# A change to a kernel

A Trainium2 kernel in raw Bass. Each change is traced through the code before it is run; then its result is given, and at the end why.

## The inputs

From the reference program:

~~~python
kernel_name = 'mk_seq_postln_d1_jaxref_r4_1df04d'
~~~

The reference program's inputs, by name, type and shape:

~~~text
L0_attn_hidden: float32 [8, 2048, 256]
L0_attn_Wk: float32 [256, 256]
L0_attn_Wv: float32 [256, 256]
L0_attn_Wr: float32 [256, 256]
L0_attn_Wo: float32 [256, 256]
L0_attn_time_decay: float32 [256]
L0_attn_time_first: float32 [256]
L0_attn_time_mix_key: float32 [256]
L0_attn_time_mix_value: float32 [256]
L0_attn_time_mix_receptance: float32 [256]
L0_ffn_ln1_g: float32 [256]
L0_ffn_ln1_b: float32 [256]
L0_ffn_w1: float32 [1024, 256]
L0_ffn_b1: float32 [1024]
L0_ffn_ln2_g: float32 [1024]
L0_ffn_ln2_b: float32 [1024]
L0_ffn_w2: float32 [256, 1024]
L0_ffn_b2: float32 [256]
~~~

## The kernel

This version passes the check below.

~~~python
from contextlib import ExitStack
import numpy as np
import concourse.bass as bass
from concourse import mybir
F32 = mybir.dt.float32
BF16 = mybir.dt.bfloat16
F16 = mybir.dt.float16
ALU = mybir.AluOpType
ACT = mybir.ActivationFunctionType
AX = mybir.AxisListType
P = 128
TOK = 512
Q = TOK // P
EPS = 1e-5
KEEPS = 4
NO_MAX = -1e38
def build(nc, x_in, x_by_channel, Wk, Wv, Wr, Wo, time_decay, time_first, mix_k, mix_v, mix_r,
          ln1_g, ln1_b, w1, b1, ln2_g, ln2_b, w2, b2, out):
    B, T, H = x_in.shape
    F = w1.shape[1]
    KC = H // P
    FC = F // P
    JT = T // TOK
    NT = B * JT
    assert H == KC * P and KC == 2 and F == FC * P and T == JT * TOK and Q == 4 and JT == 4
    x_rows = x_in.rearrange("b (j q p) h -> (b j) p q h", q=Q, p=P)
    x_cols = x_by_channel.rearrange("b (c p) t -> p b c t", p=P)
    out_rows = out.rearrange("b (j q p) h -> (b j) p q h", q=Q, p=P)
    with ExitStack() as ctx:
        def sb(name, shape, dtype=F32):
            return ctx.enter_context(nc.sbuf_tensor(name, shape, dtype))
        def ps(name, shape):
            return ctx.enter_context(nc.psum_tensor(name, shape, F32))
        def sem(name):
            return ctx.enter_context(nc.semaphore(name))
        ident = sb("ident", [P, P])
        ones = sb("ones", [P, P])
        wkvr = sb("wkvr", [P, 3, KC, H])
        wo = sb("wo", [P, KC, H])
        w1_tern = sb("w1_tern", [P, KC, F], BF16)
        w2_hi = sb("w2_hi", [P, FC, H + 1], BF16)
        w2_lo = sb("w2_lo", [P, FC, H], F16)
        tcol = sb("tcol", [P, 5, KC])
        ntd = sb("ntd", [P, KC])
        td = sb("td", [P, KC])
        htf = sb("htf", [P, KC])
        omix = sb("omix", [P, 3, KC])
        lncol = sb("lncol", [P, 2, KC])
        fcol = sb("fcol", [P, 3, FC])
        wabs = sb("wabs", [P, 2])
        wmean = sb("wmean", [P, 2])
        wscale = sb("wscale", [P, 2])
        const_row = sb("const_row", [P, H])
        init = sb("init", [P, 4])
        nhalf = sb("nhalf", [P, Q])
        x_tok = sb("x_tok", [P, 4, Q, H])
        xT = sb("xT", [P, JT, KC, TOK + 1])
        keep = sb("keep", [P, KEEPS, TOK])
        mixed = sb("mixed", [P, 3, KC, TOK])
        hist = sb("hist", [P, KC, 4, TOK + 1])
        dlt = sb("dlt", [P, KC, TOK])
        e1 = sb("e1", [P, KC, TOK])
        e2 = sb("e2", [P, KC, TOK])
        m2 = sb("m2", [P, KC, TOK])
        beta = sb("beta", [P, KC, TOK])
        val = sb("val", [P, KC, TOK])
        tr = sb("tr", [P, KC, TOK])
        rwkv = sb("rwkv", [P, KC, TOK])
        hn = sb("hn", [P, Q, H])
        x1c = sb("x1c", [P, 4, Q, H])
        hT = sb("hT", [P, KC, TOK])
        hT_hi = sb("hT_hi", [P, KC, TOK], BF16)
        hT_lo = sb("hT_lo", [P, KC, TOK], F16)
        u = sb("u", [P, FC, TOK])
        u_hi = sb("u_hi", [P, FC, TOK], BF16)
        u_lo = sb("u_lo", [P, FC, TOK], F16)
        usq = sb("usq", [P, FC, TOK])
        proj = sb("proj", [P, Q, H + 1])
        sq_tok = sb("sq_tok", [P, Q])
        z_tok = sb("z_tok", [P, Q, H])
        bn1 = sb("bn1", [P, Q, 6])
        mv1 = sb("mv1", [P, Q, 2])
        rs1 = sb("rs1", [P, 6, Q])
        rs2 = sb("rs2", [P, 8, Q])
        bn3 = sb("bn3", [P, Q, 6])
        mv3 = sb("mv3", [P, Q, 2])
        rs3 = sb("rs3", [P, 4, Q])
        kvr_ps = ps("kvr_ps", [P, 3, 512])
        up_ps = ps("up_ps", [P, 2, 512])
        row_ps = ps("row_ps", [P, 2, 512])
        sum_ps = ps("sum_ps", [P, 512])
        ld_w = sem("ld_w"); ld_wkvr = sem("ld_wkvr"); ld_ffn = sem("ld_ffn"); ld_w12 = sem("ld_w12"); ld_xT = [sem(f"ld_xT{b}") for b in range(4)]; ld_x = [sem(f"ld_x{b}") for b in range(4)]
        st_out = sem("st_out")
        s_passed = sem("s_passed"); s_ones = sem("s_ones"); s_ident = sem("s_ident"); s_init = sem("s_init"); s_half = sem("s_half")
        w_cols = sem("w_cols"); w_ntd = sem("w_ntd"); s_zero = sem("s_zero")
        w_abs = sem("w_abs"); w_sum = sem("w_sum"); w_mean = sem("w_mean"); w_inv = sem("w_inv")
        wo_done = sem("wo_done"); w1_cut = sem("w1_cut"); w1_done = sem("w1_done")
        w2_cut = sem("w2_cut"); w2_tern_done = sem("w2_tern_done"); w2_scaled = sem("w2_scaled")
        bias_done = sem("bias_done"); w2_ones = sem("w2_ones"); rows_ready = sem("rows_ready")
        mean_done = sem("mean_done"); const_done = sem("const_done"); w2_centred = sem("w2_centred")
        w2_hi_done = sem("w2_hi_done"); w2_done = sem("w2_done")
        xt_first = sem("xt_first"); v_done = sem("v_done"); split_hi = sem("split_hi"); split_done = sem("split_done")
        folded = sem("folded"); sums_ready = sem("sums_ready"); sums_done = sem("sums_done")
        kept = sem("kept"); mix_done = sem("mix_done")
        k_ready = sem("k_ready"); v_ready = sem("v_ready"); r_ready = sem("r_ready"); carried = sem("carried")
        mx_done = sem("mx_done"); dlt_done = sem("dlt_done")
        m_done = sem("m_done"); e_done = sem("e_done"); den_done = sem("den_done")
        ln_done = sem("ln_done"); barg_done = sem("barg_done"); garg_done = sem("garg_done")
        beta_done = sem("beta_done"); obeta_done = sem("obeta_done"); bv_done = sem("bv_done")
        avg_done = sem("avg_done"); wdf_done = sem("wdf_done"); gam_done = sem("gam_done")
        tr_done = sem("tr_done"); g1_done = sem("g1_done"); o1_done = sem("o1_done")
        rwkv_done = sem("rwkv_done")
        att_ready = sem("att_ready"); y_done = sem("y_done"); bn1_done = sem("bn1_done")
        mv1_done = sem("mv1_done"); rs1_step = sem("rs1_step"); rs1_fine = sem("rs1_fine"); rs1_done = sem("rs1_done")
        x1_done = sem("x1_done"); hn_done = sem("hn_done"); x1c_done = sem("x1c_done")
        ht_ready = sem("ht_ready"); ht_evac = sem("ht_evac")
        up_ready = sem("up_ready"); hi_done = sem("hi_done"); lo_a_done = sem("lo_a_done"); lo_b_done = sem("lo_b_done"); u_done = sem("u_done"); usq_done = sem("usq_done")
        down_ready = sem("down_ready"); proj_done = sem("proj_done")
        rs2_step = sem("rs2_step"); rs2_done = sem("rs2_done")
        z_done = sem("z_done"); bn3_done = sem("bn3_done"); mv3_done = sem("mv3_done")
        rs3_step = sem("rs3_step"); rs3_done = sem("rs3_done"); fin_done = sem("fin_done")
        obeta, bv, wdf = m2, e1, e2
        flat_u, flat_usq = (a[:].rearrange("p c t -> p (c t)") for a in (u, usq))
        w1_raw, w1_pos = flat_u[:, 0:FC * H], flat_u[:, FC * H:2 * FC * H]
        w2_raw, w2_pos = flat_usq[:, 0:FC * H], flat_usq[:, FC * H:2 * FC * H]
        w2_tern, w2_full = (a[:].rearrange("p c t -> p (c t)").bitcast(F32).rearrange("p (c h) -> p c h", c=FC)
                            for a in (u_lo, u_hi))
        mean_row = z_tok[:, 0, :]
        bias_rows = x1c[:, 3].rearrange("p q h -> p (q h)").rearrange("p (c m) -> p c m", c=FC)
        def here(i):
            return not isinstance(i, int) or 0 <= i < NT
        def later(i):
            return not isinstance(i, int) or i > 0
        def rounds(i, j, each):
            return (i - j) // JT * each + each if isinstance(i, int) else (i - j) * (each // JT) + each
        def steps(run, eng):
            for i in range(JT):
                run(i, i)
            with eng.Fori(1, B - 1) as b:
                for j in range(JT):
                    run(b * JT + j, j)
            for i in range(NT - JT, NT + 4):
                run(i, i % JT)
        block = ctx.enter_context(nc.Block())
        def settled(eng):
            eng.sem_inc(s_passed, 1)
        @block.sync
        def _(sp):
            def load_rows(i, j):
                sp.dma_start(x_tok[:, j], x_rows[i]).then_inc(ld_x[j], 16)
            def load_cols(j, b):
                for c in range(KC):
                    if j == 0:
                        sp.dma_start(xT[:, 0, c, 1:TOK + 1], x_cols[:, b, c, 0:TOK]).then_inc(ld_xT[0], 16)
                    else:
                        sp.dma_start(xT[:, j, c, :], x_cols[:, b, c, j * TOK - 1:(j + 1) * TOK]).then_inc(ld_xT[j], 16)
            for n, vec in enumerate((time_decay, time_first, mix_k, mix_v, mix_r)):
                sp.dma_start(tcol[:, n, :], vec).then_inc(ld_w, 16)
            load_cols(0, 0)
            for n, w in enumerate((Wk, Wv, Wr)):
                sp.dma_start(wkvr[:, n], w.rearrange("(c p) n -> p c n", p=P)).then_inc(ld_wkvr, 16)
            sp.dma_start(w1_raw.rearrange("p (c f) -> p c f", c=KC), w1.rearrange("(c p) n -> p c n", p=P)).then_inc(ld_w12, 16)
            sp.dma_start(w2_raw.rearrange("p (c h) -> p c h", c=FC), w2.rearrange("(c p) n -> p c n", p=P)).then_inc(ld_w12, 16)
            load_cols(1, 0)
            load_rows(0, 0)
            sp.dma_start(wo[:], Wo.rearrange("(c p) n -> p c n", p=P)).then_inc(ld_ffn, 16)
            for n, vec in enumerate((ln1_g, ln1_b)):
                sp.dma_start(lncol[:, n, :], vec).then_inc(ld_ffn, 16)
            for n, vec in enumerate((b1, ln2_g, ln2_b)):
                sp.dma_start(fcol[:, n, :], vec).then_inc(ld_ffn, 16)
            sp.dma_start(const_row[:], b2.partition_broadcast(P)).then_inc(ld_ffn, 16)
            load_rows(1, 1)
            for j in range(2, JT):
                load_cols(j, 0)
                load_rows(j, j)
            def step(i, j, b):
                if i is not None and here(i + 3):
                    sp.wait_ge(x1_done, i)
                    settled(sp)
                    sp.wait_ge(mix_done, 6 * i)
                    settled(sp)
                    load_rows(i + 3, (j + 3) % JT)
                    load_cols((j + 3) % JT, b if j == 0 else b + 1)
                if here(i - 4):
                    sp.wait_ge(fin_done, i - 3)
                    settled(sp)
                    sp.dma_start(out_rows[i - 4], z_tok[:]).then_inc(st_out, 16)
            for i in range(1, JT):
                step(i, i, 0)
            with sp.Fori(1, B - 1) as b:
                for j in range(JT):
                    step(b * JT + j, j, b)
            for i in range(NT - JT, NT + 4):
                step(i, i % JT, i // JT)
            sp.wait_ge(st_out, 16 * NT)
        @block.tensor
        def _(pe):
            def kvr(i):
                to_k, to_v, to_r = (0, dlt_done, k_ready), (1, v_done, v_ready), (2, tr_done, r_ready)
                for h in range(KC):
                    n = KC * i + h
                    for w, used, ready in ((to_k, to_v, to_r), (to_v, to_k, to_r))[h]:
                        if h == 0:
                            pe.wait_ge(mix_done, 6 * i + 2 * (w + 1))
                        if later(n):
                            pe.wait_ge(used, n)
                        for c in range(KC):
                            m = pe.matmul(kvr_ps[:, w, :], wkvr[:, w, c, h * P:(h + 1) * P],
                                          mixed[:, w, c, :], start=(c == 0), stop=(c == KC - 1))
                        m.then_inc(ready, 1)
            def turn_h(i):
                pe.wait_ge(hn_done, i + 1)
                if later(i):
                    pe.wait_ge(u_done, FC * i)
                for c in range(KC):
                    for q in range(Q):
                        m = pe.transpose(up_ps[:, c, q * P:(q + 1) * P], hn[:, q, c * P:(c + 1) * P], ident[:])
                    m.then_inc(ht_ready, 1)
            def att(i):
                pe.wait_ge(rwkv_done, KC * (i + 1))
                if later(i - 2):
                    pe.wait_ge(proj_done, Q * (i - 2))
                for g in range(2):
                    for q in range(2):
                        t = slice((2 * g + q) * P, (2 * g + q + 1) * P)
                        for c in range(KC):
                            m = pe.matmul(row_ps[:, g, q * H:(q + 1) * H], rwkv[:, c, t], wo[:, c, :],
                                          start=(c == 0), stop=(c == KC - 1))
                    m.then_inc(att_ready, 1)
            def sums(i):
                pe.wait_ge(folded, 3 * i + 3)
                if later(i):
                    pe.wait_ge(sums_done, i)
                for q in range(Q):
                    m = pe.matmul(sum_ps[:, q:q + 1], usq[:, 0, q * P:(q + 1) * P], ones[:, 0:1],
                                  start=True, stop=True)
                m.then_inc(sums_ready, 1)
            def up(i, between):
                pe.wait_ge(split_done, KC * (i + 1))
                for f in range(FC):
                    if f == 2 and between:
                        sums(i - 1)
                    if f >= 2:
                        pe.wait_ge(u_done, FC * i + f - 1)
                    k = 0
                    for part in (hT_hi, hT_lo):
                        for c in range(KC):
                            m = pe.matmul(up_ps[:, f % 2, :], w1_tern[:, c, f * P:(f + 1) * P], part[:, c, :],
                                          start=(k == 0), stop=(k == 3))
                            k += 1
                    m.then_inc(up_ready, 1)
            def down(i):
                if here(i + 2):
                    pe.wait_ge(y_done, 2 * (i + 3))
                for q in range(Q):
                    t = slice(q * P, (q + 1) * P)
                    if q >= 2 or not here(i + 2):
                        pe.wait_ge(proj_done, Q * i + q - 1)
                    for f in range(FC):
                        if q == 0 and f == 0:
                            pe.wait_ge(lo_a_done, i + 1)
                        if q == 0 and f == FC // 2:
                            pe.wait_ge(lo_b_done, i + 1)
                        pe.matmul(row_ps[:, q % 2, 0:H + 1], u_hi[:, f, t], w2_hi[:, f, :],
                                  start=(f == 0), stop=False)
                        pe.matmul(row_ps[:, q % 2, 0:H], u_hi[:, f, t], w2_lo[:, f, :],
                                  start=False, stop=False)
                        m = pe.matmul(row_ps[:, q % 2, 0:H + 1], u_lo[:, f, t], w2_hi[:, f, :],
                                      start=False, stop=(f == FC - 1))
                    m.then_inc(down_ready, 1)
            def weight_sums():
                pe.wait_ge(s_ones, 1)
                pe.wait_ge(w_abs, 2)
                pe.matmul(sum_ps[:, 0:2], ones[:], wabs[:], start=True, stop=True).then_inc(w_sum, 1)
            def weight_rows():
                pe.wait_ge(w_mean, 1)
                pe.wait_ge(w2_tern_done, 1)
                pe.wait_ge(bias_done, 1)
                pe.wait_ge(w2_scaled, 1)
                for f in range(FC):
                    pe.matmul(sum_ps[:, 0:H], bias_rows[:, f, :], w2_tern[:, f, :],
                              start=(f == 0), stop=(f == FC - 1))
                for f in range(FC):
                    m = pe.matmul(sum_ps[:, H:2 * H], ones[:], w2_full[:, f, :],
                                  start=(f == 0), stop=(f == FC - 1))
                m.then_inc(rows_ready, 1)
            def step(i, j):
                if here(i):
                    kvr(i)
                if isinstance(i, int) and i == 0:
                    weight_sums()
                if here(i - 2):
                    if isinstance(i, int) and i == 2:
                        pe.wait_ge(s_ident, 1)
                    turn_h(i - 2)
                if here(i - 1):
                    if isinstance(i, int) and i == 1:
                        pe.wait_ge(wo_done, 1)
                    att(i - 1)
                if isinstance(i, int) and i == 2:
                    weight_rows()
                    pe.wait_ge(w1_done, 1)
                if here(i - 2):
                    up(i - 2, here(i - 3))
                if here(i - 3):
                    if isinstance(i, int) and i == 3:
                        pe.wait_ge(mean_done, 1)
                        pe.wait_ge(w2_ones, 1)
                        pe.wait_ge(w2_done, 1)
                    down(i - 3)
                if here(i - 3) and not here(i - 2):
                    sums(i - 3)
            pe.wait_ge(ld_wkvr, 48)
            steps(step, pe)
        @block.scalar
        def _(act):
            def wkv_weights(i, h):
                n = KC * i + h
                act.wait_ge(v_ready, n + 1)
                if later(i):
                    act.wait_ge(rwkv_done, n - 1)
                act.activation(val[:, h, :], kvr_ps[:, 1, :], ACT.Copy).then_inc(v_done, 1)
                act.wait_ge(r_ready, n + 1)
                act.activation(tr[:, h, :], kvr_ps[:, 2, :], ACT.Tanh, scale=0.5).then_inc(tr_done, 1)
                act.wait_ge(m_done, 2 * n + 1)
                act.activation(e1[:, h, :], e1[:, h, :], ACT.Exp, bias=td[:, h:h + 1], scale=-1.0).then_inc(e_done, 1)
                act.wait_ge(m_done, 2 * n + 2)
                act.activation(e2[:, h, :], m2[:, h, :], ACT.Exp, bias=ntd[:, h:h + 1]).then_inc(e_done, 1)
            def split_u(i, part):
                f = slice(part * FC // 2, (part + 1) * FC // 2)
                if later(i):
                    act.wait_ge(down_ready, Q * i)
                act.wait_ge(u_done, FC * (i + 1))
                act.activation(u_hi[:, f, :], u[:, f, :], ACT.Copy).then_inc(hi_done, 1)
            def evac_h(i):
                if later(i):
                    act.wait_ge(split_done, KC * i)
                for c in range(KC):
                    act.wait_ge(ht_ready, KC * i + c + 1)
                    act.activation(hT[:, c, :], up_ps[:, c, :], ACT.Identity, bias=lncol[:, 1, c:c + 1],
                                   scale=lncol[:, 0, c:c + 1]).then_inc(ht_evac, 1)
            def ln_den(i):
                for h in range(KC):
                    act.wait_ge(den_done, KC * i + h + 1)
                    act.activation(hist[:, h, 1, 1:TOK + 1], hist[:, h, 3, 1:TOK + 1], ACT.Ln).then_inc(ln_done, 1)
            def copy_sums(i):
                act.wait_ge(sums_ready, i + 1)
                if later(i):
                    act.wait_ge(rs2_done, i)
                act.activation(sq_tok[:], sum_ps[:, 0:Q], ACT.Copy).then_inc(sums_done, 1)
            def gelus(i):
                for f in range(FC):
                    if later(i) and f == 0:
                        act.wait_ge(lo_a_done, i)
                    if later(i) and f == FC // 2:
                        act.wait_ge(lo_b_done, i)
                    act.wait_ge(up_ready, FC * i + f + 1)
                    act.activation(u[:, f, :], up_ps[:, f % 2, :], ACT.Gelu, bias=fcol[:, 0, f:f + 1],
                                   scale=wmean[:, 0:1]).then_inc(u_done, 1)
            def betas(i):
                for h in range(KC):
                    n = KC * i + h
                    act.wait_ge(barg_done, n + 1)
                    act.activation(beta[:, h, :], beta[:, h, :], ACT.Exp, bias=ntd[:, h:h + 1]).then_inc(beta_done, 1)
                    act.wait_ge(beta_done, n + 1)
                    act.activation(obeta[:, h, :], beta[:, h, :], ACT.Identity, bias=ones[:, 0:1],
                                   scale=-1.0).then_inc(obeta_done, 1)
            def gammas(i):
                for h in range(KC):
                    n = KC * i + h
                    act.wait_ge(garg_done, n + 1)
                    act.activation(dlt[:, h, :], dlt[:, h, :], ACT.Tanh, bias=htf[:, h:h + 1], scale=0.5).then_inc(gam_done, 1)
            def copy_down(i, q):
                if later(i):
                    act.wait_ge(z_done, Q * i)
                act.wait_ge(down_ready, Q * i + q + 1)
                act.activation(proj[:, q, :], row_ps[:, q % 2, 0:H + 1], ACT.Copy).then_inc(proj_done, 1)
            def squares(i, part):
                f = slice(part * FC // 2, (part + 1) * FC // 2)
                if later(i):
                    act.wait_ge(sums_ready, i)
                act.wait_ge(u_done, FC * (i + 1))
                act.activation(usq[:, f, :], u[:, f, :], ACT.Square).then_inc(usq_done, 1)
            def z_end(i):
                act.wait_ge(rs3_done, i + 1)
                for q in range(Q):
                    m = act.activation(z_tok[:, q, :], z_tok[:, q, :], ACT.Identity, bias=rs3[:, 3, q:q + 1],
                                       scale=rs3[:, 1, q:q + 1])
                m.then_inc(fin_done, 1)
            def weight_abs():
                act.wait_ge(ld_w12, 16 * 2)
                act.activation(w1_pos, w1_raw, ACT.Abs, accum_out=wabs[:, 0:1]).then_inc(w_abs, 1)
                act.activation(w2_pos, w2_raw, ACT.Abs, accum_out=wabs[:, 1:2]).then_inc(w_abs, 1)
                act.wait_ge(ld_ffn, 16 * 7)
                act.activation(wo[:], wo[:], ACT.Copy, scale=0.5).then_inc(wo_done, 1)
            def weight_scales():
                act.wait_ge(s_ones, 1)
                for f in range(FC):
                    m = act.activation(bias_rows[:, f, :], ones[:], ACT.Copy, scale=fcol[:, 2, f:f + 1])
                m.then_inc(bias_done, 1)
                act.wait_ge(w2_tern_done, 1)
                for f in range(FC):
                    m = act.activation(w2_full[:, f, :], w2_tern[:, f, :], ACT.Copy, scale=fcol[:, 1, f:f + 1])
                m.then_inc(w2_scaled, 1)
            def step(i, j):
                early = isinstance(i, int) and i < 3
                if here(i - 3):
                    if isinstance(i, int) and i == 3:
                        act.wait_ge(w2_done, 1)
                    split_u(i - 3, 0)
                if here(i):
                    wkv_weights(i, 0)
                if isinstance(i, int) and i == 0:
                    weight_abs()
                if here(i - 2) and not here(i):
                    evac_h(i - 2)
                if here(i - 3):
                    split_u(i - 3, 1)
                if here(i):
                    wkv_weights(i, 1)
                if here(i - 2) and here(i):
                    evac_h(i - 2)
                if here(i):
                    ln_den(i)
                if early:
                    betas(i)
                    gammas(i)
                if here(i - 2):
                    if isinstance(i, int) and i == 2:
                        act.wait_ge(w1_done, 1)
                    gelus(i - 2)
                if here(i - 2) and here(i - 3):
                    copy_sums(i - 3)
                if here(i - 2) and not here(i):
                    squares(i - 2, 0)
                if here(i) and not early:
                    betas(i)
                if here(i - 3):
                    copy_down(i - 3, 0)
                if here(i) and not early:
                    gammas(i)
                if isinstance(i, int) and i == 1:
                    weight_scales()
                if isinstance(i, int) and i == 2:
                    act.wait_ge(w2_centred, 1)
                    act.activation(w2_hi[:, :, 0:H], w2_full, ACT.Copy).then_inc(w2_hi_done, 1)
                if here(i - 2) and not here(i):
                    squares(i - 2, 1)
                if here(i - 3):
                    copy_down(i - 3, 1)
                if here(i - 2) and here(i):
                    squares(i - 2, 0)
                if here(i - 3):
                    copy_down(i - 3, 2)
                if here(i - 4):
                    z_end(i - 4)
                if here(i - 3):
                    copy_down(i - 3, 3)
                if here(i - 2) and here(i):
                    squares(i - 2, 1)
                if here(i - 3) and not here(i - 2):
                    copy_sums(i - 3)
            act.wait_ge(ld_w, 16 * 5)
            act.activation(ntd[:], tcol[:, 0, :], ACT.Exp).then_inc(w_ntd, 1)
            act.wait_ge(w_cols, 3)
            steps(step, act)
        @block.vector
        def _(v):
            def wkv_a(i, h):
                n = KC * i + h
                k = kvr_ps[:, 0, :]
                d = dlt[:, h, :]
                v.wait_ge(k_ready, n + 1)
                v.wait_ge(carried, n + 1)
                v.tensor_tensor_scan(hist[:, h, 0, 1:TOK + 1], td[:, h:h + 1].broadcast_to([P, TOK]), k,
                                     hist[:, h, 0, 0:1], ALU.add, ALU.max).then_inc(mx_done, 1)
                v.wait_ge(mx_done, n + 1)
                v.tensor_tensor(d, k, hist[:, h, 0, 0:TOK], ALU.subtract).then_inc(dlt_done, 1)
                v.wait_ge(dlt_done, n + 1)
                v.tensor_scalar(e1[:, h, :], d, td[:, h:h + 1], None, ALU.max).then_inc(m_done, 1)
                v.tensor_scalar(m2[:, h, :], d, td[:, h:h + 1], None, ALU.min).then_inc(m_done, 1)
            def wkv_b(i, h):
                n = KC * i + h
                v.wait_ge(e_done, 2 * n + 2)
                v.tensor_tensor_scan(hist[:, h, 3, 1:TOK + 1], e1[:, h, :], e2[:, h, :],
                                     hist[:, h, 3, 0:1], ALU.mult, ALU.add).then_inc(den_done, 1)
            def wkv_c(i, j):
                for h in range(KC):
                    n = KC * i + h
                    v.wait_ge(v_done, n + 1)
                    v.wait_ge(beta_done, n + 1)
                    v.tensor_tensor(bv[:, h, :], val[:, h, :], beta[:, h, :], ALU.mult).then_inc(bv_done, 1)
                for h in range(KC):
                    n = KC * i + h
                    v.wait_ge(bv_done, n + 1)
                    v.wait_ge(obeta_done, n + 1)
                    v.tensor_tensor_scan(hist[:, h, 2, 1:TOK + 1], obeta[:, h, :], bv[:, h, :],
                                         hist[:, h, 2, 0:1], ALU.mult, ALU.add).then_inc(avg_done, 1)
                for h in range(KC):
                    n = KC * i + h
                    v.wait_ge(avg_done, n + 1)
                    v.tensor_tensor(wdf[:, h, :], val[:, h, :], hist[:, h, 2, 0:TOK], ALU.subtract).then_inc(wdf_done, 1)
                for h in range(KC):
                    n = KC * i + h
                    v.wait_ge(wdf_done, n + 1)
                    v.wait_ge(gam_done, n + 1)
                    v.scalar_tensor_tensor(out=wdf[:, h, :], in0=dlt[:, h, :], scalar=1.0, in1=wdf[:, h, :],
                                           op0=ALU.add, op1=ALU.mult).then_inc(g1_done, 1)
                for h in range(KC):
                    n = KC * i + h
                    v.wait_ge(g1_done, n + 1)
                    v.scalar_tensor_tensor(out=wdf[:, h, :], in0=wdf[:, h, :], scalar=0.5, in1=hist[:, h, 2, 0:TOK],
                                           op0=ALU.mult, op1=ALU.add).then_inc(o1_done, 1)
                for h in range(KC):
                    n = KC * i + h
                    v.wait_ge(o1_done, n + 1)
                    v.wait_ge(tr_done, n + 1)
                    if later(i):
                        v.wait_ge(att_ready, 2 * i)
                    v.scalar_tensor_tensor(out=rwkv[:, h, :], in0=tr[:, h, :], scalar=1.0, in1=wdf[:, h, :],
                                           op0=ALU.add, op1=ALU.mult).then_inc(rwkv_done, 1)
                    v.wait_ge(garg_done, n + 1)
                    src = init[:] if j == JT - 1 else hist[:, h, :, TOK]
                    v.tensor_copy(hist[:, h, :, 0], src).then_inc(carried, 1)
            def lo_u(i):
                f = slice(0, FC // 2)
                v.wait_ge(hi_done, 2 * i + 1)
                v.tensor_tensor(u_lo[:, f, :], u[:, f, :], u_hi[:, f, :], ALU.subtract).then_inc(lo_a_done, 1)
            def mix(i, j):
                rot = 2 * (j % 2)
                if later(i):
                    v.wait_ge(r_ready, KC * i)
                for n in range(6):
                    w, c = n // KC, n % KC
                    v.wait_ge(kept, 6 * i + n + 1)
                    v.scalar_tensor_tensor(out=mixed[:, w, c, :], in0=xT[:, j, c, 1:TOK + 1],
                                           scalar=tcol[:, 2 + w, c:c + 1], in1=keep[:, (n + rot) % KEEPS, :],
                                           op0=ALU.mult, op1=ALU.add).then_inc(mix_done, 1)
            def split_h(i):
                if later(i):
                    v.wait_ge(up_ready, FC * i)
                for c in range(KC):
                    v.wait_ge(ht_evac, KC * i + c + 1)
                    v.tensor_copy(hT_hi[:, c, :], hT[:, c, :]).then_inc(split_hi, 1)
                    v.wait_ge(split_hi, KC * i + c + 1)
                    v.tensor_tensor(hT_lo[:, c, :], hT[:, c, :], hT_hi[:, c, :], ALU.subtract).then_inc(split_done, 1)
            def residual(i, j):
                v.wait_ge(ld_x[j], rounds(i, j, 16))
                y = x_tok[:, j].rearrange("p (g q) h -> p g (q h)", g=2)
                for g in range(2):
                    v.wait_ge(att_ready, 2 * i + g + 1)
                    v.tensor_tensor(y[:, g], row_ps[:, g, :], y[:, g], ALU.add).then_inc(y_done, 1)
                for q in range(Q):
                    v.wait_ge(y_done, 2 * i + q // 2 + 1)
                    m = v.bn_stats(bn1[:, q, :], x_tok[:, j, q, :])
                m.then_inc(bn1_done, 1)
                v.wait_ge(bn1_done, i + 1)
                settled(v)
                for q in range(Q):
                    m = v.bn_aggr(mv1[:, q, :], bn1[:, q, :])
                m.then_inc(mv1_done, 1)
            def norm1(i, j):
                v.wait_ge(mv1_done, i + 1)
                v.wait_ge(rs1_done, i + 1)
                if later(i):
                    v.wait_ge(ht_ready, KC * i)
                for q in range(Q):
                    m = v.tensor_scalar(hn[:, q, :], x_tok[:, j, q, :], mv1[:, q, 0:1], rs1[:, 5, q:q + 1],
                                        ALU.subtract, ALU.mult)
                m.then_inc(hn_done, 1)
                for q in range(Q):
                    m = v.tensor_scalar(x1c[:, j, q, :], x_tok[:, j, q, :], mv1[:, q, 0:1], rs1[:, 1, q:q + 1],
                                        ALU.subtract, ALU.mult)
                m.then_inc(x1_done, 1)
            def z_part(i, j):
                if later(i):
                    v.wait_ge(st_out, 16 * i)
                v.wait_ge(x1c_done, i + 1)
                v.wait_ge(rs2_done, i + 1)
                for q in range(Q):
                    v.scalar_tensor_tensor(out=z_tok[:, q, :], in0=proj[:, q, 0:H], scalar=rs2[:, 6, q:q + 1],
                                           in1=x1c[:, j, q, :], op0=ALU.mult, op1=ALU.add).then_inc(z_done, 1)
                for q in range(Q):
                    v.wait_ge(z_done, Q * i + q + 1)
                    m = v.bn_stats(bn3[:, q, :], z_tok[:, q, :])
                m.then_inc(bn3_done, 1)
                v.wait_ge(bn3_done, i + 1)
                settled(v)
                for q in range(Q):
                    m = v.bn_aggr(mv3[:, q, :], bn3[:, q, :])
                m.then_inc(mv3_done, 1)
            def cut(raw, pos, n, done):
                v.tensor_scalar(pos, raw, wscale[:, n:n + 1], 0.5, ALU.mult, ALU.is_gt).then_inc(done, 1)
                v.tensor_scalar(raw, raw, wscale[:, n:n + 1], -0.5, ALU.mult, ALU.is_lt).then_inc(done, 1)
            def weight_means():
                v.wait_ge(w_sum, 1)
                v.tensor_scalar(wmean[:], sum_ps[:, 0:2], 1.0 / (F * H), 1e-5, ALU.mult, ALU.max).then_inc(w_mean, 1)
                v.wait_ge(w_mean, 1)
                v.reciprocal(wscale[:], wmean[:]).then_inc(w_inv, 1)
                v.wait_ge(w_inv, 1)
                v.wait_ge(w_abs, 2)
            def ternary_w1():
                v.wait_ge(w1_cut, 2)
                v.tensor_tensor(w1_tern[:].rearrange("p c f -> p (c f)"), w1_pos, w1_raw, ALU.subtract).then_inc(w1_done, 1)
            def row_constants():
                v.wait_ge(rows_ready, 1)
                v.tensor_scalar(mean_row, sum_ps[:, H:2 * H], 1.0 / F, None, ALU.mult).then_inc(mean_done, 1)
                v.wait_ge(ld_ffn, 16 * 7)
                v.scalar_tensor_tensor(out=const_row[:], in0=sum_ps[:, 0:H], scalar=wmean[:, 1:2], in1=const_row[:],
                                       op0=ALU.mult, op1=ALU.add).then_inc(const_done, 1)
            def step(i, j):
                early = isinstance(i, int) and i < 3
                if here(i):
                    wkv_a(i, 0)
                if isinstance(i, int) and i == 1:
                    cut(w1_raw, w1_pos, 0, w1_cut)
                if isinstance(i, int) and i == 2:
                    ternary_w1()
                if here(i - 3):
                    lo_u(i - 3)
                if here(i):
                    wkv_a(i, 1)
                    wkv_b(i, 0)
                    wkv_b(i, 1)
                if early:
                    mix(i + 1, (j + 1) % JT)
                if isinstance(i, int) and i == 0:
                    weight_means()
                    cut(w2_raw, w2_pos, 1, w2_cut)
                if here(i - 2):
                    split_h(i - 2)
                if here(i - 1):
                    residual(i - 1, (j - 1) % JT)
                if here(i - 4):
                    z_part(i - 4, j)
                if isinstance(i, int) and i == 2:
                    row_constants()
                if early:
                    wkv_c(i, j)
                if here(i - 1):
                    norm1(i - 1, (j - 1) % JT)
                if isinstance(i, int) and i == 2:
                    v.wait_ge(w2_hi_done, 1)
                    v.tensor_tensor(w2_lo[:], w2_full, w2_hi[:, :, 0:H], ALU.subtract).then_inc(w2_done, 1)
                if here(i + 1) and not early:
                    mix(i + 1, (j + 1) % JT)
                if here(i) and not early:
                    wkv_c(i, j)
            v.wait_ge(ld_w, 16 * 5)
            v.tensor_scalar(omix[:], tcol[:, 2:5, :], -1.0, 1.0, ALU.mult, ALU.add).then_inc(w_cols, 1)
            v.tensor_scalar(htf[:], tcol[:, 1, :], 0.5, None, ALU.mult).then_inc(w_cols, 1)
            v.wait_ge(w_ntd, 1)
            v.tensor_scalar(td[:], ntd[:], -1.0, None, ALU.mult).then_inc(w_cols, 1)
            v.wait_ge(s_init, 2)
            for h in range(KC):
                v.tensor_copy(hist[:, h, :, 0], init[:]).then_inc(carried, 1)
            v.wait_ge(w_cols, 3)
            v.wait_ge(carried, 2)
            mix(0, 0)
            steps(step, v)
        @block.gpsimd
        def _(g):
            g.memset(xT[:, 0, :, 0:1], 0.0).then_inc(xt_first, 1)
            g.memset(init[:, 1:4], 0.0).then_inc(s_init, 1)
            g.memset(init[:, 0:1], NO_MAX).then_inc(s_init, 1)
            g.memset(ones[:], 1.0).then_inc(s_ones, 1)
            g.memset(nhalf[:], -0.5).then_inc(s_half, 1)
            g.memset(ident[:], 0.0).then_inc(s_zero, 1)
            g.memset(w2_hi[:, :, H:H + 1], 1.0).then_inc(w2_ones, 1)
            g.wait_ge(s_zero, 1)
            g.affine_select(out=ident[:], in_=ident[:], compare_op=ALU.not_equal, fill=1.0, base=0,
                            pattern=[[-1, P]], channel_multiplier=1).then_inc(s_ident, 1)
            g.wait_ge(s_half, 1)
            g.wait_ge(xt_first, 1)
            g.wait_ge(w_cols, 3)
            def fold(i, stage):
                half = FC >> (stage + 1)
                if stage == 0:
                    g.wait_ge(usq_done, 2 * (i + 1))
                else:
                    g.wait_ge(folded, 3 * i + stage)
                g.tensor_tensor(usq[:, 0:half, :], usq[:, 0:half, :], usq[:, half:2 * half, :], ALU.add).then_inc(folded, 1)
            def keeps(i, j, n0, n1):
                rot = 2 * (j % 2)
                g.wait_ge(ld_xT[j], rounds(i, j, 32))
                for n in range(n0, n1):
                    w, c = n // KC, n % KC
                    if later(i) or n >= KEEPS:
                        g.wait_ge(mix_done, 6 * i + n + 1 - KEEPS)
                    settled(g)
                    g.tensor_scalar(keep[:, (n + rot) % KEEPS, :], xT[:, j, c, 0:TOK], omix[:, w, c:c + 1], 0.0,
                                    ALU.mult, ALU.add).then_inc(kept, 1)
            def beta_arg(i, h):
                n = KC * i + h
                g.wait_ge(ln_done, n + 1)
                g.tensor_tensor(beta[:, h, :], m2[:, h, :], hist[:, h, 1, 1:TOK + 1], ALU.subtract).then_inc(barg_done, 1)
            def gamma_arg(i, h):
                n = KC * i + h
                g.wait_ge(m_done, 2 * n + 2)
                g.tensor_tensor(dlt[:, h, :], dlt[:, h, :], hist[:, h, 1, 0:TOK], ALU.subtract).then_inc(garg_done, 1)
            def lo_u(i):
                f = slice(FC // 2, FC)
                g.wait_ge(hi_done, 2 * i + 2)
                g.tensor_tensor(u_lo[:, f, :], u[:, f, :], u_hi[:, f, :], ALU.subtract).then_inc(lo_b_done, 1)
            def rs_ln1(i):
                g.wait_ge(mv1_done, i + 1)
                if later(i):
                    g.wait_ge(x1_done, i)
                s = 5 * i
                settled(g)
                g.tensor_scalar(rs1[:, 0, :], mv1[:, :, 1], EPS, 1.0, ALU.add, ALU.mult).then_inc(rs1_step, 1)
                g.wait_ge(rs1_step, s + 1)
                g.tensor_tensor(rs1[:, 1, :], rs1[:, 0, :], nhalf[:], ALU.pow).then_inc(rs1_step, 1)
                g.wait_ge(rs1_step, s + 2)
                g.tensor_tensor(rs1[:, 2, :], rs1[:, 1, :], mv1[:, :, 1], ALU.mult).then_inc(rs1_step, 1)
                g.wait_ge(rs1_step, s + 3)
                g.tensor_tensor(rs1[:, 3, :], rs1[:, 2, :], rs1[:, 1, :], ALU.mult).then_inc(rs1_step, 1)
                g.wait_ge(rs1_step, s + 4)
                settled(g)
                g.tensor_scalar(rs1[:, 3, :], rs1[:, 3, :], EPS, 1.0, ALU.add, ALU.mult).then_inc(rs1_step, 1)
                g.wait_ge(rs1_step, s + 5)
                g.tensor_tensor(rs1[:, 4, :], rs1[:, 3, :], nhalf[:], ALU.pow).then_inc(rs1_fine, 1)
                g.wait_ge(rs1_fine, i + 1)
                g.tensor_tensor(rs1[:, 5, :], rs1[:, 4, :], rs1[:, 1, :], ALU.mult).then_inc(rs1_done, 1)
            def add_const(i, j):
                g.wait_ge(x1_done, i + 1)
                for q in range(Q):
                    m = g.tensor_tensor(x1c[:, j, q, :], x1c[:, j, q, :], const_row[:], ALU.add)
                m.then_inc(x1c_done, 1)
            def rs_ln2(i):
                g.wait_ge(proj_done, Q * (i + 1))
                g.wait_ge(sums_done, i + 1)
                if later(i):
                    g.wait_ge(z_done, Q * i)
                s = 6 * i
                settled(g)
                g.tensor_scalar(rs2[:, 0, :], proj[:, :, H], 1.0 / F, 0.0, ALU.mult, ALU.add).then_inc(rs2_step, 1)
                g.tensor_scalar(rs2[:, 1, :], sq_tok[:], 1.0 / F, 0.0, ALU.mult, ALU.add).then_inc(rs2_step, 1)
                g.wait_ge(rs2_step, s + 2)
                g.tensor_tensor(rs2[:, 2, :], rs2[:, 0, :], rs2[:, 0, :], ALU.mult).then_inc(rs2_step, 1)
                g.wait_ge(rs2_step, s + 3)
                g.tensor_tensor(rs2[:, 3, :], rs2[:, 1, :], rs2[:, 2, :], ALU.subtract).then_inc(rs2_step, 1)
                g.wait_ge(rs2_step, s + 4)
                settled(g)
                g.tensor_scalar(rs2[:, 4, :], rs2[:, 3, :], 0.0, EPS, ALU.max, ALU.add).then_inc(rs2_step, 1)
                g.wait_ge(rs2_step, s + 5)
                g.tensor_tensor(rs2[:, 5, :], rs2[:, 4, :], nhalf[:], ALU.pow).then_inc(rs2_step, 1)
                g.wait_ge(rs2_step, s + 6)
                settled(g)
                g.tensor_scalar(rs2[:, 6, :], rs2[:, 5, :], wmean[:, 1:2], 0.0, ALU.mult, ALU.add).then_inc(rs2_done, 1)
            def rs_ln3(i):
                g.wait_ge(mv3_done, i + 1)
                if later(i):
                    g.wait_ge(fin_done, i)
                settled(g)
                g.tensor_scalar(rs3[:, 0, :], mv3[:, :, 1], EPS, 1.0, ALU.add, ALU.mult).then_inc(rs3_step, 1)
                g.tensor_scalar(rs3[:, 2, :], mv3[:, :, 0], -1.0, 0.0, ALU.mult, ALU.add).then_inc(rs3_step, 1)
                g.wait_ge(rs3_step, 3 * i + 2)
                g.tensor_tensor(rs3[:, 1, :], rs3[:, 0, :], nhalf[:], ALU.pow).then_inc(rs3_step, 1)
                g.wait_ge(rs3_step, 3 * i + 3)
                g.tensor_tensor(rs3[:, 3, :], rs3[:, 2, :], rs3[:, 1, :], ALU.mult).then_inc(rs3_done, 1)
            def ternary_w2():
                g.wait_ge(w2_cut, 2)
                g.tensor_tensor(w2_tern, w2_pos.rearrange("p (c h) -> p c h", c=FC),
                                w2_raw.rearrange("p (c h) -> p c h", c=FC), ALU.subtract).then_inc(w2_tern_done, 1)
            def centre_w2():
                g.wait_ge(mean_done, 1)
                for f in range(FC):
                    m = g.tensor_tensor(w2_full[:, f, :], w2_full[:, f, :], mean_row, ALU.subtract)
                m.then_inc(w2_centred, 1)
            def step(i, j):
                early = isinstance(i, int) and i < 3
                if here(i - 4) and here(i - 1):
                    rs_ln2(i - 4)
                if here(i - 3):
                    for stage in range(3):
                        fold(i - 3, stage)
                if here(i + 1):
                    keeps(i + 1, (j + 1) % JT, 0, KEEPS)
                if here(i - 3):
                    lo_u(i - 3)
                if here(i - 4) and not here(i - 1):
                    rs_ln2(i - 4)
                if here(i - 1) and not early:
                    rs_ln1(i - 1)
                if early:
                    keeps(i + 1, (j + 1) % JT, KEEPS, 6)
                if here(i):
                    beta_arg(i, 0)
                    beta_arg(i, 1)
                if here(i):
                    gamma_arg(i, 0)
                    gamma_arg(i, 1)
                if here(i - 1) and early:
                    rs_ln1(i - 1)
                if isinstance(i, int) and i == 0:
                    ternary_w2()
                if isinstance(i, int) and i == 2:
                    centre_w2()
                    g.wait_ge(const_done, 1)
                    add_const(0, 0)
                if here(i + 1) and not early:
                    keeps(i + 1, (j + 1) % JT, KEEPS, 6)
                if here(i - 4):
                    rs_ln3(i - 4)
                if here(i - 1) and not (isinstance(i, int) and i == 1):
                    add_const(i - 1, (j - 1) % JT)
            keeps(0, 0, 0, 6)
            steps(step, g)
_INS = ["hidden", "Wk", "Wv", "Wr", "Wo", "time_decay", "time_first", "time_mix_key", "time_mix_value",
        "time_mix_receptance"]
_FFN = ["ln1_g", "ln1_b", "w1", "b1", "ln2_g", "ln2_b", "w2", "b2"]
def kernel(**inputs):
    import concourse.bacc as bacc
    from concourse.bass_utils import run_bass_kernel_spmd
    nc = bacc.Bacc("TRN2", target_bir_lowering=False, num_devices=1)
    names = [f"L0_attn_{n}" for n in _INS] + [f"L0_ffn_{n}" for n in _FFN]
    laid = {name: inputs[name] for name in names}
    for name in laid:
        a = np.asarray(laid[name])
        if name.endswith(("_w1", "_w2")):
            laid[name] = a.T
        elif a.ndim == 1 and not name.endswith("_b2"):
            laid[name] = a.reshape(-1, P).T
    hidden = laid.pop("L0_attn_hidden")
    laid = {"hidden": hidden, "hidden_by_channel": np.transpose(np.asarray(hidden), (0, 2, 1)), **laid}
    arrays, args = {}, []
    for name, a in laid.items():
        a = np.ascontiguousarray(a)
        arrays[f"in_{name}"] = a
        args.append(nc.dram_tensor(f"in_{name}", a.shape, mybir.dt.from_np(a.dtype), kind="ExternalInput").ap())
    shape = inputs["L0_attn_hidden"].shape
    args.append(nc.dram_tensor("out", shape, F32, kind="ExternalOutput").ap())
    build(nc, *args)
    return run_bass_kernel_spmd(nc, [arrays], core_ids=[0]).results[0]["out"]
~~~

## The check

Each version is built for the chip and then run in the instruction-level simulator with its race detector on. The run must end, and the outputs must be finite and agree with the reference within bounds. A version can fail by a data race, a semaphore race, a deadlock, NaN or inf, wrong values, a read of memory that it has not written, or a refusal by the build. The simulator fills memory that was never written with NaN and refuses most reads of bytes that still belong to an earlier tile.

## Change 1, to the kernel above

~~~diff
--- before.py
+++ after.py
@@ -12,6 +12,7 @@
 TOK = 512
 Q = TOK // P
 EPS = 1e-5
+UP = 3
 KEEPS = 4
 NO_MAX = -1e38
 def build(nc, x_in, x_by_channel, Wk, Wv, Wr, Wo, time_decay, time_first, mix_k, mix_v, mix_r,
@@ -86,9 +87,9 @@
         mv3 = sb("mv3", [P, Q, 2])
         rs3 = sb("rs3", [P, 4, Q])
         kvr_ps = ps("kvr_ps", [P, 3, 512])
-        up_ps = ps("up_ps", [P, 2, 512])
+        up_ps = ps("up_ps", [P, UP, 512])
         row_ps = ps("row_ps", [P, 2, 512])
-        sum_ps = ps("sum_ps", [P, 512])
+        sum_ps = row_ps[:, 1, H + 1:H + 1 + Q]
         ld_w = sem("ld_w"); ld_wkvr = sem("ld_wkvr"); ld_ffn = sem("ld_ffn"); ld_w12 = sem("ld_w12"); ld_xT = [sem(f"ld_xT{b}") for b in range(4)]; ld_x = [sem(f"ld_x{b}") for b in range(4)]
         st_out = sem("st_out")
         s_passed = sem("s_passed"); s_ones = sem("s_ones"); s_ident = sem("s_ident"); s_init = sem("s_init"); s_half = sem("s_half")
@@ -229,8 +230,10 @@
                     m.then_inc(att_ready, 1)
             def sums(i):
                 pe.wait_ge(folded, 3 * i + 3)
-                if later(i):
-                    pe.wait_ge(sums_done, i)
+                if here(i + 2):
+                    pe.wait_ge(y_done, 2 * (i + 3))
+                if not here(i + 1):
+                    pe.wait_ge(proj_done, Q * (i + 1))
                 for q in range(Q):
                     m = pe.matmul(sum_ps[:, q:q + 1], usq[:, 0, q * P:(q + 1) * P], ones[:, 0:1],
                                   start=True, stop=True)
@@ -238,14 +241,16 @@
             def up(i, between):
                 pe.wait_ge(split_done, KC * (i + 1))
                 for f in range(FC):
-                    if f == 2 and between:
+                    if f == UP and between:
                         sums(i - 1)
-                    if f >= 2:
-                        pe.wait_ge(u_done, FC * i + f - 1)
+                    if f >= UP:
+                        pe.wait_ge(u_done, FC * i + f - UP + 1)
+                    if isinstance(i, int) and i == 0 and f == 2:
+                        pe.wait_ge(const_done, 1)
                     k = 0
                     for part in (hT_hi, hT_lo):
                         for c in range(KC):
-                            m = pe.matmul(up_ps[:, f % 2, :], w1_tern[:, c, f * P:(f + 1) * P], part[:, c, :],
+                            m = pe.matmul(up_ps[:, f % UP, :], w1_tern[:, c, f * P:(f + 1) * P], part[:, c, :],
                                           start=(k == 0), stop=(k == 3))
                             k += 1
                     m.then_inc(up_ready, 1)
@@ -256,6 +261,8 @@
                     t = slice(q * P, (q + 1) * P)
                     if q >= 2 or not here(i + 2):
                         pe.wait_ge(proj_done, Q * i + q - 1)
+                    if q == 1 and here(i + 1):
+                        pe.wait_ge(sums_done, i + 1)
                     for f in range(FC):
                         if q == 0 and f == 0:
                             pe.wait_ge(lo_a_done, i + 1)
@@ -271,17 +278,16 @@
             def weight_sums():
                 pe.wait_ge(s_ones, 1)
                 pe.wait_ge(w_abs, 2)
-                pe.matmul(sum_ps[:, 0:2], ones[:], wabs[:], start=True, stop=True).then_inc(w_sum, 1)
+                pe.matmul(row_ps[:, 0, 0:2], ones[:], wabs[:], start=True, stop=True).then_inc(w_sum, 1)
             def weight_rows():
-                pe.wait_ge(w_mean, 1)
                 pe.wait_ge(w2_tern_done, 1)
                 pe.wait_ge(bias_done, 1)
                 pe.wait_ge(w2_scaled, 1)
                 for f in range(FC):
-                    pe.matmul(sum_ps[:, 0:H], bias_rows[:, f, :], w2_tern[:, f, :],
+                    pe.matmul(up_ps[:, 2, 0:H], bias_rows[:, f, :], w2_tern[:, f, :],
                               start=(f == 0), stop=(f == FC - 1))
                 for f in range(FC):
-                    m = pe.matmul(sum_ps[:, H:2 * H], ones[:], w2_full[:, f, :],
+                    m = pe.matmul(up_ps[:, 2, H:2 * H], ones[:], w2_full[:, f, :],
                                   start=(f == 0), stop=(f == FC - 1))
                 m.then_inc(rows_ready, 1)
             def step(i, j):
@@ -296,6 +302,7 @@
                 if here(i - 1):
                     if isinstance(i, int) and i == 1:
                         pe.wait_ge(wo_done, 1)
+                        pe.wait_ge(w_mean, 1)
                     att(i - 1)
                 if isinstance(i, int) and i == 2:
                     weight_rows()
@@ -304,7 +311,6 @@
                     up(i - 2, here(i - 3))
                 if here(i - 3):
                     if isinstance(i, int) and i == 3:
-                        pe.wait_ge(mean_done, 1)
                         pe.wait_ge(w2_ones, 1)
                         pe.wait_ge(w2_done, 1)
                     down(i - 3)
@@ -355,7 +361,7 @@
                     if later(i) and f == FC // 2:
                         act.wait_ge(lo_b_done, i)
                     act.wait_ge(up_ready, FC * i + f + 1)
-                    act.activation(u[:, f, :], up_ps[:, f % 2, :], ACT.Gelu, bias=fcol[:, 0, f:f + 1],
+                    act.activation(u[:, f, :], up_ps[:, f % UP, :], ACT.Gelu, bias=fcol[:, 0, f:f + 1],
                                    scale=wmean[:, 0:1]).then_inc(u_done, 1)
             def betas(i):
                 for h in range(KC):
@@ -594,7 +600,7 @@
                 v.tensor_scalar(raw, raw, wscale[:, n:n + 1], -0.5, ALU.mult, ALU.is_lt).then_inc(done, 1)
             def weight_means():
                 v.wait_ge(w_sum, 1)
-                v.tensor_scalar(wmean[:], sum_ps[:, 0:2], 1.0 / (F * H), 1e-5, ALU.mult, ALU.max).then_inc(w_mean, 1)
+                v.tensor_scalar(wmean[:], row_ps[:, 0, 0:2], 1.0 / (F * H), 1e-5, ALU.mult, ALU.max).then_inc(w_mean, 1)
                 v.wait_ge(w_mean, 1)
                 v.reciprocal(wscale[:], wmean[:]).then_inc(w_inv, 1)
                 v.wait_ge(w_inv, 1)
@@ -604,9 +610,9 @@
                 v.tensor_tensor(w1_tern[:].rearrange("p c f -> p (c f)"), w1_pos, w1_raw, ALU.subtract).then_inc(w1_done, 1)
             def row_constants():
                 v.wait_ge(rows_ready, 1)
-                v.tensor_scalar(mean_row, sum_ps[:, H:2 * H], 1.0 / F, None, ALU.mult).then_inc(mean_done, 1)
+                v.tensor_scalar(mean_row, up_ps[:, 2, H:2 * H], 1.0 / F, None, ALU.mult).then_inc(mean_done, 1)
                 v.wait_ge(ld_ffn, 16 * 7)
-                v.scalar_tensor_tensor(out=const_row[:], in0=sum_ps[:, 0:H], scalar=wmean[:, 1:2], in1=const_row[:],
+                v.scalar_tensor_tensor(out=const_row[:], in0=up_ps[:, 2, 0:H], scalar=wmean[:, 1:2], in1=const_row[:],
                                        op0=ALU.mult, op1=ALU.add).then_inc(const_done, 1)
             def step(i, j):
                 early = isinstance(i, int) and i < 3
~~~

### Trace

1. Hunks in order:
   - `UP = 3` is new.
   - `up_ps` grows from 2 banks to 3, and `sum_ps` becomes columns H+1..H+4 of `row_ps` bank 1.
   - `sums` drops its `sums_done` wait and gains `y_done` and `proj_done` waits.
   - `up` rotates over 3 banks, calls `sums` at f=3, and waits `const_done` at i=0, f=2.
   - `down` waits `sums_done` at q=1.
   - `weight_sums` targets `row_ps[:, 0, 0:2]`; `weight_rows` targets `up_ps[:, 2]` and loses its `w_mean` wait.
   - PE step 1 gains `w_mean`; PE step 3 loses `mean_done`.
   - `gelus`, `weight_means` and `row_constants` read the new places.

2. Space and operands. The banks are kvr 3 + up 3 + row 2 = 8, exactly the 8 that PSUM has. KC == 2 gives H = 256, so `sum_ps` is fp32 columns 257..260 of bank 1, inside 512 and element aligned. is an access pattern sliced again by `sum_ps[:, q:q+1]`, as the `flat_u` pattern already is. ScalarE and VectorE may read PSUM, and no GpSimd line touches it.

3. The up ring. Three folds with `half = FC >> (stage + 1)` ending at one slab give FC = 8. Tile f uses bank f % 3. At f=3 the wait is `u_done >= 8i+1`, meaning gelu 0 is finished with bank 0. At f=7 it is 8i+5, meaning gelu 4 is finished with bank 1. The count is right. Across tiles, f=5 leaves bank 2, and next come `turn_h` in banks 0 and 1 and f=2 in bank 2. `turn_h(i)` waits `u_done >= 8i`, so every earlier gelu is over. The evacuation of banks 0 and 1 is covered by `split_done >= 2(i+1)`, which follows `ht_evac`. `gelus` reads `f % UP`, the same bank.

4. Start-up, bank 0 of row. `weight_sums` writes columns 0:2 at step 0. VectorE reads them and raises `w_mean`. The next writer is `att(0)` at step 1, behind the new `pe.wait_ge(w_mean, 1)`. Can that hang? VectorE reaches `weight_means` in its step 0 after `mix(1)`, which needs `kvr(0)` and `kept`, neither behind `att(0)`. No cycle forms.

5. Start-up, up bank 2. `weight_rows` runs at PE step 2 after `turn_h(0)`, which uses banks 0 and 1 only. Its second group's `start` clears the bank's bits, but the first group (columns 0:256) has finished and its data stays. VectorE reads both halves; `const_done` is on the second read. `up(0)` writes banks 0 and 1, then waits `const_done` before f=2. VectorE reaches `row_constants` after `split_h(0)` and `residual(1)`; these need `turn_h(0)` and `att(1)`, both issued earlier. It needs no up tile of f >= 2, so this wait is met. The dropped `w_mean` wait is repeated at step 1. The dropped `mean_done` wait is implied by `const_done`.

6. Middle trip, step i=8: PE runs `kvr(8)`, `turn_h(6)`, `att(7)`, `up(6)` with `sums(5)` at f=3, `down(5)`.
   - `att(7)` fills both row banks, after `proj_done >= 20`, so `down(4)` has been copied.
   - `sums(5)` waits `y_done >= 16`. `residual(7)` raises the count to 16, so bank 1 has been read.
   - Its `start=True` clears bits in bank 1, where no group is open.
   - `down(5)` q=0 writes bank 0 while ScalarE may read bank 1: different banks.
   - q=1 waits `sums_done >= 6`, which is `copy_sums(5)`.
   - q=3 waits `proj_done >= 22`, the copy of q=1.
   This chain replaces the removed `sums_done` wait.

7. Is there a cycle in that trip? `residual(7)` follows `split_h(6)` on VectorE, needing `turn_h(6)`, which is issued before `sums`. `folded >= 18` needs `squares(5)`, done on ScalarE in step 7, and GpSimd's preceding `rs_ln2(4)`, whose copies are also step 7. `copy_sums(5)` stands after `gelus(6)`, which needs all of `up(6)`, none of it behind `down(5)` q=1. Then `copy_down(5, 0)` follows. The first trip, `sums(0)` at step 3, waits `y_done >= 6`, given by `residual(2)` of that step. No loop closes.

8. Step NT+1 is the delicate one. `att` is absent, and `sums(NT-2)` has neither new wait, since `here(i+2)` is false and `here(i+1)` true. Can it write bank 1 while ScalarE still copies q=3 of `down(NT-3)`? `folded` does not help: at step NT, `squares(NT-2, 1)` comes before `copy_down(NT-3, 1)`, and GpSimd folds before `rs_ln2(NT-3)`. However `up(NT-1)` first waits `split_done >= 2NT`. That needs `ht_evac` from `evac_h(NT-1)`, a ScalarE instruction of step NT+1, queued after `copy_down(NT-3, 3)`. The Trainium skill states under "PSUM — Partial Sum Buffer" that the ScalarE queue is strict FIFO and that engine-attached updates fire on completion. The copy therefore precedes f=3. `residual(NT-1)` was already covered by the `y_done >= 2NT` wait in `down(NT-3)`.

9. Rest of the tail. `down(NT-2)` takes `proj_done` waits for q=0 and q=1, plus `sums_done >= NT-1`, reached by `copy_sums(NT-2)` before ScalarE's `copy_down`. At step NT+2, `down(NT-1)` skips `sums_done`, since its sums come afterwards. `sums(NT-1)` then waits `proj_done >= 4NT`. ScalarE makes all four copies before `copy_sums(NT-1)`. Between them `z_end(NT-2)` needs `rs_ln2(NT-2)`, whose `sums_done >= NT-1` was met a step earlier; GpSimd's preceding `fold(NT-1)` needs squares from step NT+1. This drains.

10. Loop forms. Inside `Fori` the index is symbolic, `here` is true and `not here` false, so the body emits the `y_done` and `sums_done` waits and no tail wait. The `const_done` wait is guarded by `isinstance(i, int)`.

11. Weighing. No fault was found in space, counts, bank sharing or wait cycles. The riskiest new access is `sums(NT-2)` writing row bank 1 at step NT+1; `pe.wait_ge(split_done, KC * (i + 1))` closes it through ScalarE's queue order. The remaining risk is a detector that reads that indirect chain more strictly. The forecast is a pass.

Verdict before the run: it passes the check (chance of passing: 88 in 100).

### Result

The version passed the check.

## Why change 1 passed

A near version failed with a data race:

~~~text
PsumBankConflict: PSUM bank conflict (core 0): PE WRITE(row_ps) and the earlier Activation READ(row_ps) both use PSUM bank 7, partitions 0-31, and nothing orders them: the earlier instruction is Activation instruction #104 and engine PE is only synchronized with Activation instructions through #100.
Prior Instruction I-2912 : ACT Activation wait:S[sums_ready]>=1 out=[dt.float32@sq_tok_set:[[4, 128], [1, 4]]] in=[dt.float32@row_ps_set+769:[[1024, 128], [1, 4]], 0, 1, 0] func=ActivationFunctionType.Copy  update:S[sums_done]++1
[cut]
~~~

From that version to this one:

~~~diff
--- before.py
+++ after.py
@@ -233,6 +233,6 @@
                 if here(i + 2):
                     pe.wait_ge(y_done, 2 * (i + 3))
-                if later(i):
-                    pe.wait_ge(sums_done, i)
+                if not here(i + 1):
+                    pe.wait_ge(proj_done, Q * (i + 1))
                 for q in range(Q):
                     m = pe.matmul(sum_ps[:, q:q + 1], usq[:, 0, q * P:(q + 1) * P], ones[:, 0:1],
@@ -262,4 +262,6 @@
                     if q >= 2 or not here(i + 2):
                         pe.wait_ge(proj_done, Q * i + q - 1)
+                    if q == 1 and here(i + 1):
+                        pe.wait_ge(sums_done, i + 1)
                     for f in range(FC):
                         if q == 0 and f == 0:
~~~

The change puts `sum_ps` at columns 257 to 260 of row bank 1, the bank that `down` fills when `q % 2` is 1. It could most easily break between `sums(i)` and that write: ScalarE may still be running `copy_sums`. What keeps it right is `if q == 1 and here(i + 1): pe.wait_ge(sums_done, i + 1)`.

As a wait on the sums' own reader, the near version had only `pe.wait_ge(sums_done, i)` inside `sums(i)`. That wait covers the previous tile's copy, and comes before the matmuls whose own copy then needs guarding. Its message shows an Activation read waiting on `sums_ready` >= 1, which is `copy_sums(0)`, at offset 769 = 512 + 257. The PE write is likely `down(0)` at q=1; the message does not name it.

On the last tile the order is reversed, with `sums` following `down`. There `if not here(i + 1): pe.wait_ge(proj_done, Q * (i + 1))` holds the sums back until all four copies are out. The near version lacked this too; its failure there is not run.

The message gives the rule: two engines on one PSUM bank and the same partitions must be ordered. The Trainium skill's "PSUM — Partial Sum Buffer" page states the same by bank and quadrant, even for disjoint columns. In the kernel before the change `sum_ps` was a separate tensor, so these accesses did not share a bank.

The trace in hindsight. Step 6 decided it: with `sums_done >= 6` before q=1 of `down(5)`, `copy_sums(5)` has left bank 1, the very ordering the near version lacked. Step 9 covers the reversed last tile with `proj_done >= 4NT`, and step 8 the tile before it, where the order is only indirect, through `split_done` and ScalarE's queue. Recounted, 16, 20, 22 and 18 in steps 6 and 7 hold, as do 8i+1 and 8i+5 in step 3. The pass settles the doubt in step 11 that the detector might reject the indirect chain, and shows that the wait cycles asked about in steps 4, 5 and 7 do not occur in the simulator. It settles nothing about a chip.

To carry over. When a small PSUM result moves into a bank that another matmul group uses, check that the next PE write to any column of that bank waits for the small result's own reader, at this tile's count and not the previous one's. Check the first and last tiles separately where the order of the two groups changes.
